# A change to a kernel

A Trainium2 kernel in Tile for eight cores. Each change is traced through the code before it is run; then its result is given, and at the end why.

## The inputs

From the reference program:

~~~python
kernel_name = 'mk_xattn_ffn_d1_seqx_r2_c2380f'
_drawn_inputs = setup_float32
def setup_float32(seed: int=0):
    np.random.seed(seed)
    _w = jnp.asarray
    def _rec_inputs():
        import jax
        import jax.numpy as jnp
        _rk = jax.random.key(0)
        x = -0.0003929 + 0.9999 * jax.random.normal(jax.random.fold_in(_rk, 1), (8, 512, 2048), jnp.float32)
        _lenS = 512 - jax.random.randint(jax.random.fold_in(_rk, 7), (8,), 0, max(1, 512 // 4) + 1, jnp.int32)
        _lenS2 = 512 - jax.random.randint(jax.random.fold_in(_rk, 8), (8,), 0, max(1, 512 // 4) + 1, jnp.int32)
        _ctx_4096P = jax.random.normal(jax.random.fold_in(_rk, 11), (8, 16, 2048), jnp.float32)
        _ctx_4096c = jax.random.dirichlet(jax.random.fold_in(_rk, 511), 0.3 * jnp.ones((16,), jnp.float32), (8, 512))
        _ctx_4096t = jnp.einsum('bsk,bkd->bsd', _ctx_4096c, _ctx_4096P)
        _ctx_4096t = _ctx_4096t * jax.lax.rsqrt(jnp.mean(jnp.square(_ctx_4096t)) + 1e-12) * 0.953939
        ctx_4096 = 2.81802e-05 + 1.00001 * (_ctx_4096t + 0.3 * jax.random.normal(jax.random.fold_in(_rk, 611), (8, 512, 2048), jnp.float32))
        return (x, ctx_4096)
    x, ctx_4096 = _rec_inputs()
    def _L0_xattn_setup():
        import jax, jax.numpy as jnp
        import numpy as np
        EMB_DIM = 256
        HEADS = 8
        key = jax.random.key(0)
        kq, kk, kv = jax.random.split(key, 3)
        B, C, N = (8, EMB_DIM, 2048)
        q = jax.random.normal(kq, (B, C, N), dtype=jnp.float32)
        k = jax.random.normal(kk, (B, C, N), dtype=jnp.float32)
        v = jax.random.normal(kv, (B, C, N), dtype=jnp.float32)
        return {'q': q, 'k': k, 'v': v}
    _L0_xattn_all = _L0_xattn_setup()
    _L0_xattn_in = {k: v for k, v in _L0_xattn_all.items() if k in ()}
    del _L0_xattn_all
    def _L0_ffn_setup():
        import jax, jax.numpy as jnp
        import numpy as np
        LORA_SCALE = 16.0 / jnp.sqrt(16.0)
        TOP_K = 2
        key = jax.random.key(0)
        k1, k2, k3, k4 = jax.random.split(key, 4)
        B_, S, D, O, E, R = (4, 1024, 2048, 2048, 4, 16)
        x = jax.random.normal(k1, (B_, S, D), dtype=jnp.float32)
        router_w = jax.random.normal(k2, (E, D), dtype=jnp.float32) * 0.02
        A = jax.random.normal(k3, (E, R, D), dtype=jnp.float32) * 0.02
        B = jax.random.normal(k4, (O,), dtype=jnp.float32)
        B = jax.random.normal(k4, (E, O, R), dtype=jnp.float32) * 0.02
        return {'x': x, 'router_w': router_w, 'A': A, 'B': B}
    _L0_ffn_all = _L0_ffn_setup()
    _L0_ffn_in = {k: v for k, v in _L0_ffn_all.items() if k in ('router_w', 'A', 'B')}
    del _L0_ffn_all
    return {'x': x, 'ctx_4096': ctx_4096, 'L0_ffn_router_w': _L0_ffn_in['router_w'], 'L0_ffn_A': _L0_ffn_in['A'], 'L0_ffn_B': _L0_ffn_in['B']}
def setup_float32(seed=0):
    import zlib
    import numpy as np
    out = dict(_drawn_inputs(seed))
    spreads = {}
    factors = {}
    for name, (base, spread) in spreads.items():
        noise = np.random.default_rng([zlib.crc32(name.encode()), seed]).standard_normal(out[name].shape)
        drawn = base * np.exp(spread * noise) if base else spread * noise
        out[name] = jnp.asarray(drawn.astype(out[name].dtype))
    for name, factor in factors.items():
        out[name] = (out[name] * factor).astype(out[name].dtype)
    return out
def setup_inputs():
    return {k: jnp.asarray(v).astype(jnp.bfloat16) for k, v in setup_float32(0).items()}
~~~

## The kernel

This version passes the check below.

~~~python
from concourse import mybir, bass
from concourse.libnrt import PhysicalAddress, get_dma_mask_from_physical, logical_to_physical_core_id
from concourse.masks import make_identity
BF = mybir.dt.bfloat16
F32 = mybir.dt.float32
OP = mybir.AluOpType
ACT = mybir.ActivationFunctionType
AX = mybir.AxisListType
P = 128
N = 2048
NB = 16
T = 4
E, R = 4, 16
ER = E * R
KW = E + ER
EPS = 1e-5
NSEM = 3
NWARM = 40
KPE = (0,)
def input_shard_spec():
    b = ("core_a", "core_b", "hbm")
    return {"x": (b, None, None), "ctx_4096": (b, None, None)}
def kernel(tc, ins, outs):
    nc = tc.nc
    xf = ins["x"].rearrange("a (t p) n -> (a t) p n", p=P)
    cf = ins["ctx_4096"].rearrange("a (t p) n -> (a t) p n", p=P)
    of = outs[0].rearrange("b (t p) n -> (b t) p n", p=P)
    V, S, G, PE = nc.vector, nc.scalar, nc.gpsimd, nc.tensor
    with (
        tc.sbuf_pool(name="const", bufs=1) as const,
        tc.sbuf_pool(name="io", bufs=1) as io,
        tc.sbuf_pool(name="work", bufs=2) as work,
        tc.sbuf_pool(name="small", bufs=3) as small,
        tc.psum_pool(name="ps_tp", bufs=2) as ps_tp,
        tc.psum_pool(name="ps_mm", bufs=3) as ps_mm,
        tc.psum_pool(name="ps_kv", bufs=1) as ps_kv,
        tc.psum_pool(name="ps_ga", bufs=1) as ps_ga,
        tc.psum_pool(name="ps_pj", bufs=1) as ps_pj,
    ):
        I32 = mybir.dt.int32
        xt = [io.tile([P, N], BF, name=f"x{t}") for t in range(T)]
        xT = [io.tile([P, NB, P], BF, name=f"xT{t}") for t in range(T)]
        cT = [io.tile([P, NB, P], BF, name=f"cT{t}") for t in range(T)]
        ct = [None] * T
        ot = xt
        recv = [[io.tile([P, N], BF, name=f"recv{r}_{t}") if r else None for t in range(T)] for r in range(8)]
        def load_x(t):
            nc.sync.dma_start(out=xt[t][:], in_=xf[t])
        def load_c(t):
            ct[t] = work.tile([P, N], BF, name="c")
            nc.sync.dma_start(out=ct[t][:], in_=cf[t])
        def load_xT(t):
            nc.sync.dma_start_transpose(out=xT[t][:], in_=xf[t])
        def load_cT(t):
            nc.sync.dma_start_transpose(out=cT[t][:], in_=cf[t])
        nc.sync.dma_start(out=xt[0][:, 0:1024], in_=xf[0][:, 0:1024])
        nc.sync.dma_start(out=xt[0][:, 1024:2048], in_=xf[0][:, 1024:2048])
        load_c(0)
        wrow = work.tile([P, N], BF, name="ekT")
        nc.sync.dma_start(out=wrow[0:E, :], in_=ins["L0_ffn_router_w"][:, :])
        nc.sync.dma_start(out=wrow[E:KW, :], in_=ins["L0_ffn_A"].rearrange("e r n -> (e r) n"))
        load_cT(0)
        load_xT(0)
        bnat = work.tile([P, E, N // P, R], BF, name="aT4", bufs=1)
        nc.sync.dma_start(out=bnat[:], in_=ins["L0_ffn_B"].rearrange("e (p j) r -> p e j r", p=P))
        load_xT(1)
        load_x(1)
        load_c(1)
        load_cT(1)
        for t in (2, 3):
            load_xT(t)
            load_cT(t)
        for t in (2, 3):
            load_x(t)
            load_c(t)
        ident = const.tile([P, P], BF, name="ident")
        make_identity(nc, ident[:])
        mhalf = const.tile([P, 1], F32, name="mhalf")
        G.memset(mhalf[:], -0.5)
        ones = const.tile([P, P], BF, name="ones")
        G.memset(ones[:], 1.0)
        mxn = [const.tile([P, P], BF, name=f"mxn{i}") for i in range(4)]
        gmp = [const.tile([P, P], BF, name=f"gm{i}") for i in range(2)]
        for m in mxn + gmp:
            G.memset(m[:], 0.0)
        sel = const.tile([P, 8, 2, 64], BF, name="sel")
        G.tensor_copy(
            out=sel[:],
            in_=ident[:, 0:16].rearrange("p (j g) -> p j g", g=2).unsqueeze(3).to_broadcast([P, 8, 2, 64]),
        )
        ones_bd = const.tile([P, P], BF, name="ones_bd")
        G.memset(ones_bd[:], 0.0)
        G.memset(ones_bd[0:64, 0:64], 1.0)
        G.memset(ones_bd[64:128, 64:128], 1.0)
        ones2 = const.tile([P, 2], BF, name="ones2")
        G.memset(ones2[:], 0.0)
        G.memset(ones2[0:64, 0:1], 1.0)
        G.memset(ones2[64:128, 1:2], 1.0)
        invn = const.tile([P, 1], BF, name="invn")
        G.memset(invn[:], 1.0 / N)
        GW = KW + 1
        wc = const.tile([P, NB, GW], BF, name="wc")
        G.memset(wc[:, :, KW:GW], 1.0 / N)
        l8 = [const.tile([P, 8], F32, name=f"l8_{i}") for i in range(2)]
        for i in range(2):
            G.memset(l8[i][:], -3.0e38)
        bT = const.tile([P, N], BF, name="bT")
        G.memset(bT[ER:P, :], 0.0)
        sumw = const.tile([P, KW], F32, name="sumw")
        bjer = const.tile([P, NB, E, R], BF, name="bjer")
        G.tensor_copy(out=bjer[:], in_=bnat[:].rearrange("p e j r -> p j e r"))
        def warmup(n):
            wu = ps_mm.tile([P, 512], F32, name="mm")
            for i in range(n):
                PE.matmul(wu[:, 0:P], lhsT=ident[:], rhs=ident[:], start=True, stop=True)
        def weights_w():
            for h in range(2):
                wp = ps_mm.tile([P, 8, P], BF, name="mm")
                for j in range(8):
                    PE.transpose(wp[:, j, 0:KW], wrow[0:KW, (h * 8 + j) * P : (h * 8 + j + 1) * P], ident[0:KW, 0:KW])
                S.copy(wc[:, h * 8 : h * 8 + 8, 0:KW], wp[:, :, 0:KW])
        def weights_b():
            sp = ps_pj.tile([P, 512], F32, name="pj")
            for j in range(NB):
                PE.matmul(sp[:, 0:KW], lhsT=ones[:], rhs=wc[:, j, 0:KW], start=(j == 0), stop=(j == NB - 1))
            S.copy(sumw[:], sp[:, 0:KW])
            bTv = bT[:].rearrange("k (p j) -> k j p", j=NB)
            for h in range(2):
                bp = ps_mm.tile([P, 8, P], BF, name="mm")
                for j in range(8):
                    PE.transpose(bp[0:ER, j, :], bjer[:, h * 8 + j].rearrange("p e r -> p (e r)"), ident[:])
                S.copy(bTv[0:ER, h * 8 : h * 8 + 8, :], bp[0:ER])
        class St:
            pass
        def moments(ga, sx, w):
            dg = small.tile([P, P], F32, name="dg", bufs=2)
            ss = small.tile([P, 1], F32, name="ss")
            V.scalar_tensor_tensor(out=dg[:], in0=ga, scalar=1.0 / N, in1=ident[:], op0=OP.mult, op1=OP.mult, accum_out=ss[:])
            nmean = small.tile([P, 1], F32, name="nmean", bufs=5)
            V.tensor_scalar(out=nmean[:], in0=sx, scalar1=-1.0, scalar2=None, op0=OP.mult)
            V.scalar_tensor_tensor(out=w, in0=sx, scalar=nmean[:], in1=ss[:], op0=OP.mult, op1=OP.add)
            V.tensor_scalar(out=w, in0=w, scalar1=0.0, scalar2=EPS, op0=OP.max, op1=OP.add)
            return nmean
        def rsqrt(w):
            y = small.tile([P, 1], F32, name="y")
            u = small.tile([P, 1], F32, name="u")
            hw = small.tile([P, 1], F32, name="hw")
            yi = y[:].bitcast(I32)
            V.tensor_scalar(out=yi, in0=w[:].bitcast(I32), scalar1=1, scalar2=None, op0=OP.logical_shift_right)
            V.tensor_scalar(out=hw[:], in0=w[:], scalar1=-0.5, scalar2=None, op0=OP.mult)
            V.tensor_scalar(out=yi, in0=yi, scalar1=-1, scalar2=0x5F3759DF, op0=OP.mult, op1=OP.add)
            for i in range(2):
                V.scalar_tensor_tensor(out=u[:], in0=y[:], scalar=y[:], in1=hw[:], op0=OP.mult, op1=OP.mult)
                V.scalar_tensor_tensor(out=y[:], in0=u[:], scalar=1.5, in1=y[:], op0=OP.add, op1=OP.mult)
            return y
        wln = const.tile([P, T], F32, name="wln")
        rln = const.tile([P, T], F32, name="rln")
        def st_bn(d):
            x = xt[d.t]
            st = small.tile([P, 4, V.BN_STATS_DIM], F32, name="st", bufs=1)
            for k in range(4):
                V.bn_stats(out=st[:, k, :], in_=x[:, k * 512 : (k + 1) * 512])
            d.mv = small.tile([P, V.BN_AGGR_DIM], F32, name="mv")
            V.bn_aggr(out=d.mv[:], in_=st[:])
            V.tensor_scalar(out=wln[:, d.t : d.t + 1], in0=d.mv[:, 1:2], scalar1=EPS, scalar2=None, op0=OP.add)
        def st_stats(d):
            t = d.t
            ga = ps_ga.tile([P, 512], F32, name="ga")
            pj = ps_pj.tile([P, 512], F32, name="pj")
            for b in range(NB):
                PE.matmul(ga[:, 0:P], lhsT=xT[t][:, b], rhs=xT[t][:, b], start=(b == 0), stop=(b == NB - 1))
                PE.matmul(pj[:, 0:1], lhsT=xT[t][:, b], rhs=invn[:], start=(b == 0), stop=(b == NB - 1))
            d.nmean = moments(ga[:, 0:P], pj[:, 0:1], wln[:, t : t + 1])
        def st_pow(lo, hi):
            G.tensor_tensor(out=rln[:, lo:hi], in0=wln[:, lo:hi], in1=mhalf[:].to_broadcast([P, hi - lo]), op=OP.pow)
        def st_q0(d):
            x = xt[d.t]
            V.tensor_scalar(out=x[:], in0=x[:], scalar1=d.mv[:, 0:1], scalar2=rln[:, d.t : d.t + 1], op0=OP.subtract, op1=OP.mult)
        def st_q(d):
            x, rstd = xt[d.t], rln[:, d.t : d.t + 1]
            nb = small.tile([P, 1], F32, name="nb")
            V.tensor_tensor(out=nb[:], in0=d.nmean[:], in1=rstd, op=OP.mult)
            for h in range(4):
                hs = slice(h * 512, (h + 1) * 512)
                S.activation(x[:, hs], x[:, hs], ACT.Identity, bias=nb[:], scale=rstd)
        def st_km1(d):
            c = ct[d.t]
            d.m1 = work.tile([P, 1024], BF, name="m1", bufs=1)
            V.tensor_tensor(out=d.m1[:, 0:1024], in0=c[:, 0:1024], in1=c[:, 1024:2048], op=OP.max)
        def st_km2(d):
            m1 = d.m1
            V.tensor_tensor(out=m1[:, 0:512], in0=m1[:, 0:512], in1=m1[:, 512:1024], op=OP.max)
            V.tensor_tensor(out=m1[:, 0:256], in0=m1[:, 0:256], in1=m1[:, 256:512], op=OP.max)
            km = small.tile([P, 1], F32, name="km")
            V.tensor_reduce(out=km[:], in_=m1[:, 0:256], axis=AX.X, op=OP.max, negate=True)
            d.dk = small.tile([P, P], BF, name="dk")
            V.tensor_scalar(out=d.dk[:], in0=ident[:], scalar1=km[:], scalar2=None, op0=OP.mult)
        def st_qmax(d, h):
            if h == 0:
                d.mT = [None, None]
            d.mT[h] = small.tile([P, P], BF, name=f"mT{h}")
            mx = mxn[(d.t % 2) * 2 + h]
            tp = ps_tp.tile([P, 8, P], BF, name="tp")
            for j in range(8):
                b = h * 8 + j
                PE.transpose(tp[:, j, :], xt[d.t][:, b * P : (b + 1) * P], ident[:])
            V.tensor_reduce(
                out=mx[:, 0:16].rearrange("p (j g) -> p j g", g=2),
                in_=tp[:].rearrange("p j (g c) -> p j g c", g=2),
                axis=AX.X, op=OP.max, negate=True,
            )
            PE.transpose(tp[:, 0, :], mx[:], ident[:])
            S.copy(d.mT[h][:], tp[:, 0, :])
        def st_ek(d):
            t = d.t
            d.kvp = kv = ps_kv.tile([P, 512], F32, name="kv")
            d.ekT = ekT = work.tile([P, NB, P], BF, name="ekT")
            if t in KPE:
                for k in range(4):
                    bs = slice(k * 4, (k + 1) * 4)
                    kp = ps_mm.tile([P, 512], F32, name="mm")
                    PE.matmul(kp[:], lhsT=ident[:], rhs=cT[t][:, bs, :], start=True, stop=False)
                    PE.matmul(kp[:], lhsT=ones[:], rhs=d.dk[:].unsqueeze(1).to_broadcast([P, 4, P]), start=False, stop=True)
                    S.activation(ekT[:, bs, :], kp[:].rearrange("p (j c) -> p j c", c=P), ACT.Exp)
            else:
                PE.matmul(kv[:, 384:512], lhsT=ones[:], rhs=d.dk[:], start=True, stop=True)
                mB = small.tile([P, P], BF, name="mB", bufs=2)
                S.copy(mB[:], kv[:, 384:512])
                for h in range(2):
                    bs = slice(h * 8, (h + 1) * 8)
                    V.tensor_tensor(
                        out=ekT[:, bs, :], in0=cT[t][:, bs, :], in1=mB[:].unsqueeze(1).to_broadcast([P, 8, P]), op=OP.add
                    )
                    S.activation(ekT[:, bs, :], ekT[:, bs, :], ACT.Exp)
        def st_kv(d):
            t, kv, ekT = d.t, d.kvp, d.ekT
            for b in range(NB):
                PE.matmul(kv[:, 0:P], lhsT=ekT[:, b, :], rhs=cT[t][:, b, :], start=(b == 0), stop=(b == NB - 1))
            for b in range(NB):
                PE.matmul(kv[:, P : P + 1], lhsT=ekT[:, b, :], rhs=ones[:, 0:1], start=(b == 0), stop=(b == NB - 1))
            kr = small.tile([P, 1], F32, name="kr")
            V.reciprocal(kr[:], kv[:, P : P + 1])
            d.kvs = small.tile([P, P], BF, name="kvs")
            V.scalar_tensor_tensor(out=d.kvs[:], in0=kv[:, 0:P], scalar=kr[:], in1=ones_bd[:], op0=OP.mult, op1=OP.mult)
        def st_sub(d):
            q = xt[d.t]
            for k in range(4):
                cs = slice(k * 512, (k + 1) * 512)
                sp = ps_mm.tile([P, 512], F32, name="mm")
                PE.matmul(sp[:], lhsT=ident[:], rhs=q[:, cs], start=True, stop=False)
                for j in range(4):
                    b = k * 4 + j
                    PE.matmul(
                        sp[:, j * P : (j + 1) * P],
                        lhsT=sel[:, b % 8].rearrange("p g c -> p (g c)"),
                        rhs=d.mT[b // 8][:], start=False, stop=(j == 3),
                    )
                S.activation(q[:, cs], sp[:], ACT.Exp)
        def st_attn(d):
            t, e = d.t, xt[d.t]
            rx = [None, None]
            aT = [None] * 4
            def sums(h):
                sc_ps = d.kvp[:, 256 + h * 16 : 272 + h * 16]
                for j in range(8):
                    b = h * 8 + j
                    PE.matmul(sc_ps[:, j * 2 : j * 2 + 2], lhsT=e[:, b * P : (b + 1) * P], rhs=ones2[:], start=True, stop=True)
                rx[h] = small.tile([P, 16], F32, name="rx")
                V.reciprocal(rx[h][:], sc_ps)
            def attn(k):
                ap = ps_mm.tile([P, 512], F32, name="mm")
                for j in range(4):
                    b = k * 4 + j
                    PE.matmul(ap[:, j * P : (j + 1) * P], lhsT=e[:, b * P : (b + 1) * P], rhs=d.kvs[:], start=True, stop=True)
                r0 = (k % 2) * 8
                aT[k] = work.tile([P, 4, P], BF, name="aT", bufs=4)
                V.tensor_tensor(
                    out=aT[k][:].rearrange("p b (g c) -> p (b g) c", g=2),
                    in0=ap[:].rearrange("p (b c) -> p b c", c=64),
                    in1=rx[k // 2][:, r0 : r0 + 8].unsqueeze(2).to_broadcast([P, 8, 64]), op=OP.mult,
                )
            def resid(k):
                bs = slice(k * 4, (k + 1) * 4)
                xp = ps_mm.tile([P, 512], F32, name="mm")
                PE.matmul(xp[:], lhsT=ident[:], rhs=aT[k][:], start=True, stop=False)
                PE.matmul(xp[:], lhsT=ident[:], rhs=xT[t][:, bs, :], start=False, stop=True)
                S.copy(xT[t][:, bs, :], xp[:].rearrange("p (j c) -> p j c", c=P))
            sums(0)
            attn(0)
            attn(1)
            sums(1)
            resid(0)
            attn(2)
            resid(1)
            attn(3)
            resid(2)
            resid(3)
        def st_gram(d):
            t = d.t
            d.ga = ps_ga.tile([P, 512], F32, name="ga")
            d.pj = ps_pj.tile([P, 512], F32, name="pj")
            for b in range(NB):
                PE.matmul(d.ga[:, 0:P], lhsT=xT[t][:, b], rhs=xT[t][:, b], start=(b == 0), stop=(b == NB - 1))
                PE.matmul(d.pj[:, 0:GW], lhsT=xT[t][:, b], rhs=wc[:, b, :], start=(b == 0), stop=(b == NB - 1))
        def st_gates1(d):
            pj = d.pj
            w = small.tile([P, 1], F32, name="w")
            nmean = moments(d.ga[:, 0:P], pj[:, KW:GW], w[:])
            l = l8[d.t % 2]
            V.scalar_tensor_tensor(out=l[:, 0:E], in0=sumw[:, 0:E], scalar=nmean[:], in1=pj[:, 0:E], op0=OP.mult, op1=OP.add)
            d.r2 = r2 = rsqrt(w)
            d.top = top = small.tile([P, 8], F32, name="top")
            V.max(out=top[:], in_=l[:])
            ntop = small.tile([P, 1], F32, name="ntop")
            V.scalar_tensor_tensor(out=ntop[:], in0=top[:, 0:1], scalar=-1.0, in1=r2[:], op0=OP.mult, op1=OP.mult)
            d.eg = small.tile([P, E], F32, name="eg")
            S.activation(d.eg[:], l[:, 0:E], ACT.Exp, bias=ntop[:], scale=r2[:])
            d.hm = small.tile([P, ER], F32, name="hm", bufs=2)
            V.scalar_tensor_tensor(out=d.hm[:], in0=sumw[:, E:KW], scalar=nmean[:], in1=pj[:, E:KW], op0=OP.mult, op1=OP.add)
        def st_gates2(d):
            l = l8[d.t % 2]
            g = small.tile([P, E], F32, name="g")
            gs = small.tile([P, 1], F32, name="gs")
            V.scalar_tensor_tensor(
                out=g[:], in0=l[:, 0:E], scalar=d.top[:, 1:2], in1=d.eg[:], op0=OP.is_ge, op1=OP.mult, accum_out=gs[:]
            )
            sc = small.tile([P, 1], F32, name="sc")
            V.reciprocal(sc[:], gs[:])
            V.scalar_tensor_tensor(out=sc[:], in0=d.r2[:], scalar=4.0, in1=sc[:], op0=OP.mult, op1=OP.mult)
            gm = gmp[d.t % 2]
            V.scalar_tensor_tensor(
                out=gm[:, 0:ER].rearrange("p (e r) -> p e r", e=E),
                in0=d.hm[:].rearrange("p (e r) -> p e r", e=E), scalar=sc[:],
                in1=g[:].unsqueeze(2).to_broadcast([P, E, R]), op0=OP.mult, op1=OP.mult,
            )
            gp = d.pj[:, 256:320].bitcast(BF)
            PE.transpose(gp, gm[:], ident[:])
            d.gT = small.tile([P, P], BF, name="gT")
            S.copy(d.gT[:], gp)
        def st_out(d):
            t = d.t
            for k in range(4):
                cs = slice(k * 512, (k + 1) * 512)
                fp = ps_tp.tile([P, 512], F32, name="tp")
                PE.matmul(fp[:], lhsT=d.gT[:], rhs=bT[:, cs], start=True, stop=False)
                for j in range(4):
                    PE.matmul(fp[:, j * P : (j + 1) * P], lhsT=xT[t][:, k * 4 + j], rhs=ident[:], start=False, stop=(j == 3))
                S.copy(ot[t][:, cs], fp[:])
        ds = []
        for t in range(T):
            d = St()
            d.t = t
            ds.append(d)
        with tc.manual_schedule(engines={mybir.EngineType.DVE}):
            warmup(NWARM)
            weights_w()
            st_bn(ds[0])
            st_pow(0, 1)
            st_km1(ds[0])
            st_q0(ds[0])
            st_km2(ds[0])
            st_qmax(ds[0], 0)
            st_qmax(ds[0], 1)
            st_ek(ds[0])
            st_sub(ds[0])
            st_km1(ds[1])
            st_km2(ds[1])
            st_kv(ds[0])
            st_stats(ds[1])
            st_pow(1, 2)
            st_attn(ds[0])
            weights_b()
            st_gram(ds[0])
            st_q(ds[1])
            for t in range(T):
                nx = ds[t + 1] if t + 1 < T else None
                if nx:
                    st_ek(nx)
                st_gates1(ds[t])
                if nx:
                    st_qmax(nx, 0)
                st_gates2(ds[t])
                if nx:
                    st_qmax(nx, 1)
                    if t + 2 < T:
                        st_km1(ds[t + 2])
                        st_km2(ds[t + 2])
                    st_kv(nx)
                    st_sub(nx)
                    if t == 0:
                        st_stats(ds[2])
                        st_stats(ds[3])
                        st_pow(2, 4)
                    if t + 2 < T:
                        st_q(ds[t + 2])
                    st_out(ds[t])
                    st_attn(nx)
                    st_gram(nx)
                else:
                    st_out(ds[t])
        shared = [recv[r][t][:] for r in range(1, 8) for t in range(T)]
        groups = [[1], [2, 3], [4, 5, 6, 7]]
        with tc.collective(replica_groups=[list(range(8))], shared_outs=shared, sems=NSEM * T) as cc:
            for arm in tc.SwitchCoreId([mybir.EngineType.Pool, mybir.EngineType.SP], n=512):
                rank = arm.logical % 8
                if rank == 0:
                    cc.wait_entry_barrier(synchronizes=shared)
                    for t in range(T):
                        nc.sync.dma_start(out=of[t], in_=ot[t][:])
                        for gi, grp in enumerate(groups):
                            n = 0
                            for r in grp:
                                src = logical_to_physical_core_id(arm.logical + r, arm.node_id_4, trn_type="TRN2")
                                n += get_dma_mask_from_physical(src, arm.pa.phys).bit_count()
                            cc.wait_inc(cc.sems[t * NSEM + gi], n, acquire=[recv[r][t][:] for r in grp])
                            for r in grp:
                                nc.sync.dma_start(out=of[r * T + t], in_=recv[r][t][:])
                else:
                    dphys = logical_to_physical_core_id(arm.logical - rank, arm.node_id_4, trn_type="TRN2")
                    dst = PhysicalAddress.from_phys(dphys)
                    mask = get_dma_mask_from_physical(arm.pa.phys, dphys)
                    gi = next(i for i, grp in enumerate(groups) if rank in grp)
                    for t in range(T):
                        cc.remote_dma(
                            recv[rank][t][:], ot[t][:], remote_sem=cc.sems[t * NSEM + gi],
                            pid=dst.pnc, routing_id=dst.rid, dma_engine_mask=mask,
                        )
~~~

## The check

Each version is built for the chip and then run in the instruction-level simulator with its race detector on. The run must end, and the outputs must be finite and agree with the reference within bounds. A version can fail by a data race, a semaphore race, a deadlock, NaN or inf, wrong values, a read of memory that it has not written, or a refusal by the build. The simulator fills memory that was never written with NaN and refuses most reads of bytes that still belong to an earlier tile. Tile gives a tile its slot at its first write; tiles of one tag take their slots in the order in which the code first writes them, while other ready work may be reordered; a deadlock over slots is found when the kernel is built.

## Change 1, to the kernel above

~~~diff
--- before.py
+++ after.py
@@ -1,4 +1,4 @@
-from concourse import mybir, bass
+from concourse import mybir
 from concourse.libnrt import PhysicalAddress, get_dma_mask_from_physical, logical_to_physical_core_id
 from concourse.masks import make_identity
 BF = mybir.dt.bfloat16
@@ -16,7 +16,6 @@
 EPS = 1e-5
 NSEM = 3
 NWARM = 40
-KPE = (0,)
 def input_shard_spec():
     b = ("core_a", "core_b", "hbm")
     return {"x": (b, None, None), "ctx_4096": (b, None, None)}
@@ -46,33 +45,27 @@
         recv = [[io.tile([P, N], BF, name=f"recv{r}_{t}") if r else None for t in range(T)] for r in range(8)]
         def load_x(t):
             nc.sync.dma_start(out=xt[t][:], in_=xf[t])
-        def load_c(t):
-            ct[t] = work.tile([P, N], BF, name="c")
-            nc.sync.dma_start(out=ct[t][:], in_=cf[t])
         def load_xT(t):
             nc.sync.dma_start_transpose(out=xT[t][:], in_=xf[t])
         def load_cT(t):
             nc.sync.dma_start_transpose(out=cT[t][:], in_=cf[t])
         nc.sync.dma_start(out=xt[0][:, 0:1024], in_=xf[0][:, 0:1024])
         nc.sync.dma_start(out=xt[0][:, 1024:2048], in_=xf[0][:, 1024:2048])
-        load_c(0)
+        load_cT(0)
         wrow = work.tile([P, N], BF, name="ekT")
         nc.sync.dma_start(out=wrow[0:E, :], in_=ins["L0_ffn_router_w"][:, :])
         nc.sync.dma_start(out=wrow[E:KW, :], in_=ins["L0_ffn_A"].rearrange("e r n -> (e r) n"))
-        load_cT(0)
+        load_xT(1)
         load_xT(0)
-        bnat = work.tile([P, E, N // P, R], BF, name="aT4", bufs=1)
+        load_x(1)
+        load_cT(1)
+        bnat = work.tile([P, E, N // P, R], BF, name="bnat", bufs=1)
         nc.sync.dma_start(out=bnat[:], in_=ins["L0_ffn_B"].rearrange("e (p j) r -> p e j r", p=P))
-        load_xT(1)
-        load_x(1)
-        load_c(1)
-        load_cT(1)
-        for t in (2, 3):
-            load_xT(t)
-            load_cT(t)
-        for t in (2, 3):
-            load_x(t)
-            load_c(t)
+        load_xT(2)
+        load_cT(2)
+        load_x(2)
+        load_xT(3)
+        load_cT(3)
         ident = const.tile([P, P], BF, name="ident")
         make_identity(nc, ident[:])
         mhalf = const.tile([P, 1], F32, name="mhalf")
@@ -119,11 +112,11 @@
                 for j in range(8):
                     PE.transpose(wp[:, j, 0:KW], wrow[0:KW, (h * 8 + j) * P : (h * 8 + j + 1) * P], ident[0:KW, 0:KW])
                 S.copy(wc[:, h * 8 : h * 8 + 8, 0:KW], wp[:, :, 0:KW])
-        def weights_b():
             sp = ps_pj.tile([P, 512], F32, name="pj")
             for j in range(NB):
                 PE.matmul(sp[:, 0:KW], lhsT=ones[:], rhs=wc[:, j, 0:KW], start=(j == 0), stop=(j == NB - 1))
             S.copy(sumw[:], sp[:, 0:KW])
+        def weights_b():
             bTv = bT[:].rearrange("k (p j) -> k j p", j=NB)
             for h in range(2):
                 bp = ps_mm.tile([P, 8, P], BF, name="mm")
@@ -141,18 +134,16 @@
             V.scalar_tensor_tensor(out=w, in0=sx, scalar=nmean[:], in1=ss[:], op0=OP.mult, op1=OP.add)
             V.tensor_scalar(out=w, in0=w, scalar1=0.0, scalar2=EPS, op0=OP.max, op1=OP.add)
             return nmean
-        def rsqrt(w):
-            y = small.tile([P, 1], F32, name="y")
+        def rsqrt(w, y):
             u = small.tile([P, 1], F32, name="u")
             hw = small.tile([P, 1], F32, name="hw")
-            yi = y[:].bitcast(I32)
-            V.tensor_scalar(out=yi, in0=w[:].bitcast(I32), scalar1=1, scalar2=None, op0=OP.logical_shift_right)
-            V.tensor_scalar(out=hw[:], in0=w[:], scalar1=-0.5, scalar2=None, op0=OP.mult)
+            yi = y.bitcast(I32)
+            V.tensor_scalar(out=yi, in0=w.bitcast(I32), scalar1=1, scalar2=None, op0=OP.logical_shift_right)
+            V.tensor_scalar(out=hw[:], in0=w, scalar1=-0.5, scalar2=None, op0=OP.mult)
             V.tensor_scalar(out=yi, in0=yi, scalar1=-1, scalar2=0x5F3759DF, op0=OP.mult, op1=OP.add)
             for i in range(2):
-                V.scalar_tensor_tensor(out=u[:], in0=y[:], scalar=y[:], in1=hw[:], op0=OP.mult, op1=OP.mult)
-                V.scalar_tensor_tensor(out=y[:], in0=u[:], scalar=1.5, in1=y[:], op0=OP.add, op1=OP.mult)
-            return y
+                V.scalar_tensor_tensor(out=u[:], in0=y, scalar=y, in1=hw[:], op0=OP.mult, op1=OP.mult)
+                V.scalar_tensor_tensor(out=y, in0=u[:], scalar=1.5, in1=y, op0=OP.add, op1=OP.mult)
         wln = const.tile([P, T], F32, name="wln")
         rln = const.tile([P, T], F32, name="rln")
         def st_bn(d):
@@ -166,11 +157,11 @@
         def st_stats(d):
             t = d.t
             ga = ps_ga.tile([P, 512], F32, name="ga")
-            pj = ps_pj.tile([P, 512], F32, name="pj")
             for b in range(NB):
                 PE.matmul(ga[:, 0:P], lhsT=xT[t][:, b], rhs=xT[t][:, b], start=(b == 0), stop=(b == NB - 1))
-                PE.matmul(pj[:, 0:1], lhsT=xT[t][:, b], rhs=invn[:], start=(b == 0), stop=(b == NB - 1))
-            d.nmean = moments(ga[:, 0:P], pj[:, 0:1], wln[:, t : t + 1])
+            for b in range(NB):
+                PE.matmul(ga[:, P : P + 1], lhsT=xT[t][:, b], rhs=invn[:], start=(b == 0), stop=(b == NB - 1))
+            d.nmean = moments(ga[:, 0:P], ga[:, P : P + 1], wln[:, t : t + 1])
         def st_pow(lo, hi):
             G.tensor_tensor(out=rln[:, lo:hi], in0=wln[:, lo:hi], in1=mhalf[:].to_broadcast([P, hi - lo]), op=OP.pow)
         def st_q0(d):
@@ -180,126 +171,124 @@
             x, rstd = xt[d.t], rln[:, d.t : d.t + 1]
             nb = small.tile([P, 1], F32, name="nb")
             V.tensor_tensor(out=nb[:], in0=d.nmean[:], in1=rstd, op=OP.mult)
-            for h in range(4):
-                hs = slice(h * 512, (h + 1) * 512)
-                S.activation(x[:, hs], x[:, hs], ACT.Identity, bias=nb[:], scale=rstd)
+            V.tensor_scalar(out=x[:, 0:1024], in0=x[:, 0:1024], scalar1=rstd, scalar2=nb[:], op0=OP.mult, op1=OP.add)
+            S.activation(x[:, 1024:2048], x[:, 1024:2048], ACT.Identity, bias=nb[:], scale=rstd)
         def st_km1(d):
-            c = ct[d.t]
-            d.m1 = work.tile([P, 1024], BF, name="m1", bufs=1)
-            V.tensor_tensor(out=d.m1[:, 0:1024], in0=c[:, 0:1024], in1=c[:, 1024:2048], op=OP.max)
+            c = cT[d.t]
+            d.m1 = work.tile([P, 8, P], BF, name="m1", bufs=1)
+            V.tensor_tensor(out=d.m1[:], in0=c[:, 0:8], in1=c[:, 8:16], op=OP.max)
         def st_km2(d):
             m1 = d.m1
-            V.tensor_tensor(out=m1[:, 0:512], in0=m1[:, 0:512], in1=m1[:, 512:1024], op=OP.max)
-            V.tensor_tensor(out=m1[:, 0:256], in0=m1[:, 0:256], in1=m1[:, 256:512], op=OP.max)
+            V.tensor_tensor(out=m1[:, 0:4], in0=m1[:, 0:4], in1=m1[:, 4:8], op=OP.max)
+            V.tensor_tensor(out=m1[:, 0:2], in0=m1[:, 0:2], in1=m1[:, 2:4], op=OP.max)
+            V.tensor_tensor(out=m1[:, 0:1], in0=m1[:, 0:1], in1=m1[:, 1:2], op=OP.max)
+        def st_km3(d, host):
+            kp = host.kvp[:, 320:384].bitcast(BF)
+            PE.transpose(kp, d.m1[:, 0], ident[:])
             km = small.tile([P, 1], F32, name="km")
-            V.tensor_reduce(out=km[:], in_=m1[:, 0:256], axis=AX.X, op=OP.max, negate=True)
+            V.tensor_reduce(out=km[:], in_=kp, axis=AX.X, op=OP.max, negate=True)
             d.dk = small.tile([P, P], BF, name="dk")
             V.tensor_scalar(out=d.dk[:], in0=ident[:], scalar1=km[:], scalar2=None, op0=OP.mult)
-        def st_qmax(d, h):
+        def st_mB(d, host):
+            PE.matmul(host.kvp[:, 384:512], lhsT=ones[:], rhs=d.dk[:], start=True, stop=True)
+            d.mB = small.tile([P, P], BF, name="mB", bufs=2)
+            S.copy(d.mB[:], host.kvp[:, 384:512])
+        def st_qT(d, h):
             if h == 0:
-                d.mT = [None, None]
+                d.mT, d.tp = [None, None], [None, None]
             d.mT[h] = small.tile([P, P], BF, name=f"mT{h}")
-            mx = mxn[(d.t % 2) * 2 + h]
-            tp = ps_tp.tile([P, 8, P], BF, name="tp")
+            d.tp[h] = ps_tp.tile([P, 8, P], BF, name="tp")
             for j in range(8):
                 b = h * 8 + j
-                PE.transpose(tp[:, j, :], xt[d.t][:, b * P : (b + 1) * P], ident[:])
+                PE.transpose(d.tp[h][:, j, :], xt[d.t][:, b * P : (b + 1) * P], ident[:])
+        def st_mx(d, h):
+            mx = mxn[(d.t % 2) * 2 + h]
             V.tensor_reduce(
                 out=mx[:, 0:16].rearrange("p (j g) -> p j g", g=2),
-                in_=tp[:].rearrange("p j (g c) -> p j g c", g=2),
+                in_=d.tp[h][:].rearrange("p j (g c) -> p j g c", g=2),
                 axis=AX.X, op=OP.max, negate=True,
             )
-            PE.transpose(tp[:, 0, :], mx[:], ident[:])
-            S.copy(d.mT[h][:], tp[:, 0, :])
+        def st_mT(d, h):
+            mx = mxn[(d.t % 2) * 2 + h]
+            PE.transpose(d.tp[h][:, 0, :], mx[:], ident[:])
+            S.copy(d.mT[h][:], d.tp[h][:, 0, :])
+        def st_kvp(d):
+            d.kvp = ps_kv.tile([P, 512], F32, name="kv")
+            d.ekT = work.tile([P, NB, P], BF, name="ekT")
+        def st_ek_pe(d, k):
+            bs = slice(k * 4, (k + 1) * 4)
+            kp = ps_mm.tile([P, 512], F32, name="mm")
+            PE.matmul(kp[:], lhsT=ident[:], rhs=cT[d.t][:, bs, :], start=True, stop=False)
+            PE.matmul(kp[:], lhsT=ones[:], rhs=d.dk[:].unsqueeze(1).to_broadcast([P, 4, P]), start=False, stop=True)
+            S.activation(d.ekT[:, bs, :], kp[:].rearrange("p (j c) -> p j c", c=P), ACT.Exp)
         def st_ek(d):
-            t = d.t
-            d.kvp = kv = ps_kv.tile([P, 512], F32, name="kv")
-            d.ekT = ekT = work.tile([P, NB, P], BF, name="ekT")
-            if t in KPE:
-                for k in range(4):
-                    bs = slice(k * 4, (k + 1) * 4)
-                    kp = ps_mm.tile([P, 512], F32, name="mm")
-                    PE.matmul(kp[:], lhsT=ident[:], rhs=cT[t][:, bs, :], start=True, stop=False)
-                    PE.matmul(kp[:], lhsT=ones[:], rhs=d.dk[:].unsqueeze(1).to_broadcast([P, 4, P]), start=False, stop=True)
-                    S.activation(ekT[:, bs, :], kp[:].rearrange("p (j c) -> p j c", c=P), ACT.Exp)
-            else:
-                PE.matmul(kv[:, 384:512], lhsT=ones[:], rhs=d.dk[:], start=True, stop=True)
-                mB = small.tile([P, P], BF, name="mB", bufs=2)
-                S.copy(mB[:], kv[:, 384:512])
-                for h in range(2):
-                    bs = slice(h * 8, (h + 1) * 8)
-                    V.tensor_tensor(
-                        out=ekT[:, bs, :], in0=cT[t][:, bs, :], in1=mB[:].unsqueeze(1).to_broadcast([P, 8, P]), op=OP.add
-                    )
-                    S.activation(ekT[:, bs, :], ekT[:, bs, :], ACT.Exp)
+            for h in range(2):
+                bs = slice(h * 8, (h + 1) * 8)
+                V.tensor_tensor(
+                    out=d.ekT[:, bs, :], in0=cT[d.t][:, bs, :], in1=d.mB[:].unsqueeze(1).to_broadcast([P, 8, P]), op=OP.add
+                )
+                S.activation(d.ekT[:, bs, :], d.ekT[:, bs, :], ACT.Exp)
         def st_kv(d):
             t, kv, ekT = d.t, d.kvp, d.ekT
             for b in range(NB):
                 PE.matmul(kv[:, 0:P], lhsT=ekT[:, b, :], rhs=cT[t][:, b, :], start=(b == 0), stop=(b == NB - 1))
             for b in range(NB):
                 PE.matmul(kv[:, P : P + 1], lhsT=ekT[:, b, :], rhs=ones[:, 0:1], start=(b == 0), stop=(b == NB - 1))
+        def st_kvs(d):
             kr = small.tile([P, 1], F32, name="kr")
-            V.reciprocal(kr[:], kv[:, P : P + 1])
+            V.reciprocal(kr[:], d.kvp[:, P : P + 1])
             d.kvs = small.tile([P, P], BF, name="kvs")
-            V.scalar_tensor_tensor(out=d.kvs[:], in0=kv[:, 0:P], scalar=kr[:], in1=ones_bd[:], op0=OP.mult, op1=OP.mult)
-        def st_sub(d):
+            V.scalar_tensor_tensor(out=d.kvs[:], in0=d.kvp[:, 0:P], scalar=kr[:], in1=ones_bd[:], op0=OP.mult, op1=OP.mult)
+        def st_sub(d, k):
             q = xt[d.t]
-            for k in range(4):
-                cs = slice(k * 512, (k + 1) * 512)
-                sp = ps_mm.tile([P, 512], F32, name="mm")
-                PE.matmul(sp[:], lhsT=ident[:], rhs=q[:, cs], start=True, stop=False)
-                for j in range(4):
-                    b = k * 4 + j
-                    PE.matmul(
-                        sp[:, j * P : (j + 1) * P],
-                        lhsT=sel[:, b % 8].rearrange("p g c -> p (g c)"),
-                        rhs=d.mT[b // 8][:], start=False, stop=(j == 3),
-                    )
-                S.activation(q[:, cs], sp[:], ACT.Exp)
-        def st_attn(d):
-            t, e = d.t, xt[d.t]
-            rx = [None, None]
-            aT = [None] * 4
-            def sums(h):
-                sc_ps = d.kvp[:, 256 + h * 16 : 272 + h * 16]
-                for j in range(8):
-                    b = h * 8 + j
-                    PE.matmul(sc_ps[:, j * 2 : j * 2 + 2], lhsT=e[:, b * P : (b + 1) * P], rhs=ones2[:], start=True, stop=True)
-                rx[h] = small.tile([P, 16], F32, name="rx")
-                V.reciprocal(rx[h][:], sc_ps)
-            def attn(k):
-                ap = ps_mm.tile([P, 512], F32, name="mm")
-                for j in range(4):
-                    b = k * 4 + j
-                    PE.matmul(ap[:, j * P : (j + 1) * P], lhsT=e[:, b * P : (b + 1) * P], rhs=d.kvs[:], start=True, stop=True)
-                r0 = (k % 2) * 8
-                aT[k] = work.tile([P, 4, P], BF, name="aT", bufs=4)
-                V.tensor_tensor(
-                    out=aT[k][:].rearrange("p b (g c) -> p (b g) c", g=2),
-                    in0=ap[:].rearrange("p (b c) -> p b c", c=64),
-                    in1=rx[k // 2][:, r0 : r0 + 8].unsqueeze(2).to_broadcast([P, 8, 64]), op=OP.mult,
+            cs = slice(k * 512, (k + 1) * 512)
+            sp = ps_mm.tile([P, 512], F32, name="mm")
+            PE.matmul(sp[:], lhsT=ident[:], rhs=q[:, cs], start=True, stop=False)
+            for j in range(4):
+                b = k * 4 + j
+                PE.matmul(
+                    sp[:, j * P : (j + 1) * P],
+                    lhsT=sel[:, b % 8].rearrange("p g c -> p (g c)"),
+                    rhs=d.mT[b // 8][:], start=False, stop=(j == 3),
                 )
-            def resid(k):
-                bs = slice(k * 4, (k + 1) * 4)
-                xp = ps_mm.tile([P, 512], F32, name="mm")
-                PE.matmul(xp[:], lhsT=ident[:], rhs=aT[k][:], start=True, stop=False)
-                PE.matmul(xp[:], lhsT=ident[:], rhs=xT[t][:, bs, :], start=False, stop=True)
-                S.copy(xT[t][:, bs, :], xp[:].rearrange("p (j c) -> p j c", c=P))
-            sums(0)
-            attn(0)
-            attn(1)
-            sums(1)
-            resid(0)
-            attn(2)
-            resid(1)
-            attn(3)
-            resid(2)
-            resid(3)
-        def st_gram(d):
+            S.activation(q[:, cs], sp[:], ACT.Exp)
+        def st_sums(d, h):
+            if h == 0:
+                d.rx, d.aT = [None, None], [None] * 4
+            sc_ps = d.kvp[:, 256 + h * 16 : 272 + h * 16]
+            e = xt[d.t]
+            for j in range(8):
+                b = h * 8 + j
+                PE.matmul(sc_ps[:, j * 2 : j * 2 + 2], lhsT=e[:, b * P : (b + 1) * P], rhs=ones2[:], start=True, stop=True)
+            d.rx[h] = small.tile([P, 16], F32, name="rx")
+        def st_rx(d, h):
+            V.reciprocal(d.rx[h][:], d.kvp[:, 256 + h * 16 : 272 + h * 16])
+        def st_attn(d, k):
+            e = xt[d.t]
+            ap = ps_mm.tile([P, 512], F32, name="mm")
+            for j in range(4):
+                b = k * 4 + j
+                PE.matmul(ap[:, j * P : (j + 1) * P], lhsT=e[:, b * P : (b + 1) * P], rhs=d.kvs[:], start=True, stop=True)
+            r0 = (k % 2) * 8
+            d.aT[k] = work.tile([P, 4, P], BF, name="aT", bufs=4)
+            V.tensor_tensor(
+                out=d.aT[k][:].rearrange("p b (g c) -> p (b g) c", g=2),
+                in0=ap[:].rearrange("p (b c) -> p b c", c=64),
+                in1=d.rx[k // 2][:, r0 : r0 + 8].unsqueeze(2).to_broadcast([P, 8, 64]), op=OP.mult,
+            )
+        def st_resid(d, k):
             t = d.t
-            d.ga = ps_ga.tile([P, 512], F32, name="ga")
-            d.pj = ps_pj.tile([P, 512], F32, name="pj")
-            for b in range(NB):
+            bs = slice(k * 4, (k + 1) * 4)
+            xp = ps_mm.tile([P, 512], F32, name="mm")
+            PE.matmul(xp[:], lhsT=ident[:], rhs=xT[t][:, bs, :], start=True, stop=False)
+            PE.matmul(xp[:], lhsT=ident[:], rhs=d.aT[k][:], start=False, stop=True)
+            S.copy(xT[t][:, bs, :], xp[:].rearrange("p (j c) -> p j c", c=P))
+        def st_gram(d, k):
+            t = d.t
+            if k == 0:
+                d.ga = ps_ga.tile([P, 512], F32, name="ga")
+                d.pj = ps_pj.tile([P, 512], F32, name="pj")
+            for b in range(k * 4, k * 4 + 4):
                 PE.matmul(d.ga[:, 0:P], lhsT=xT[t][:, b], rhs=xT[t][:, b], start=(b == 0), stop=(b == NB - 1))
                 PE.matmul(d.pj[:, 0:GW], lhsT=xT[t][:, b], rhs=wc[:, b, :], start=(b == 0), stop=(b == NB - 1))
         def st_gates1(d):
@@ -308,7 +297,8 @@
             nmean = moments(d.ga[:, 0:P], pj[:, KW:GW], w[:])
             l = l8[d.t % 2]
             V.scalar_tensor_tensor(out=l[:, 0:E], in0=sumw[:, 0:E], scalar=nmean[:], in1=pj[:, 0:E], op0=OP.mult, op1=OP.add)
-            d.r2 = r2 = rsqrt(w)
+            d.r2 = r2 = small.tile([P, 1], F32, name="r2")
+            rsqrt(w[:], r2[:])
             d.top = top = small.tile([P, 8], F32, name="top")
             V.max(out=top[:], in_=l[:])
             ntop = small.tile([P, 1], F32, name="ntop")
@@ -333,71 +323,133 @@
                 in0=d.hm[:].rearrange("p (e r) -> p e r", e=E), scalar=sc[:],
                 in1=g[:].unsqueeze(2).to_broadcast([P, E, R]), op0=OP.mult, op1=OP.mult,
             )
+        def st_gT(d):
             gp = d.pj[:, 256:320].bitcast(BF)
-            PE.transpose(gp, gm[:], ident[:])
+            PE.transpose(gp, gmp[d.t % 2][:], ident[:])
             d.gT = small.tile([P, P], BF, name="gT")
             S.copy(d.gT[:], gp)
-        def st_out(d):
+        def st_out(d, k):
             t = d.t
-            for k in range(4):
-                cs = slice(k * 512, (k + 1) * 512)
-                fp = ps_tp.tile([P, 512], F32, name="tp")
-                PE.matmul(fp[:], lhsT=d.gT[:], rhs=bT[:, cs], start=True, stop=False)
-                for j in range(4):
-                    PE.matmul(fp[:, j * P : (j + 1) * P], lhsT=xT[t][:, k * 4 + j], rhs=ident[:], start=False, stop=(j == 3))
-                S.copy(ot[t][:, cs], fp[:])
+            cs = slice(k * 512, (k + 1) * 512)
+            fp = ps_tp.tile([P, 512], F32, name="tp")
+            PE.matmul(fp[:], lhsT=d.gT[:], rhs=bT[:, cs], start=True, stop=False)
+            for j in range(4):
+                PE.matmul(fp[:, j * P : (j + 1) * P], lhsT=xT[t][:, k * 4 + j], rhs=ident[:], start=False, stop=(j == 3))
+            S.copy(ot[t][:, cs], fp[:])
         ds = []
         for t in range(T):
             d = St()
             d.t = t
             ds.append(d)
-        with tc.manual_schedule(engines={mybir.EngineType.DVE}):
+        def attention(d, mid):
+            st_kvs(d)
+            st_rx(d, 0)
+            st_attn(d, 0)
+            st_attn(d, 1)
+            mid()
+            st_resid(d, 0)
+            st_rx(d, 1)
+            st_attn(d, 2)
+            st_resid(d, 1)
+            st_attn(d, 3)
+            st_gram(d, 0)
+            st_resid(d, 2)
+            st_gram(d, 1)
+            st_resid(d, 3)
+        ENG = mybir.EngineType
+        with tc.manual_schedule(engines={ENG.DVE, ENG.PE, ENG.Activation}):
+            d0, d1, d2, d3 = ds
             warmup(NWARM)
+            st_bn(d0)
+            st_pow(0, 1)
+            st_kvp(d0)
             weights_w()
-            st_bn(ds[0])
-            st_pow(0, 1)
-            st_km1(ds[0])
-            st_q0(ds[0])
-            st_km2(ds[0])
-            st_qmax(ds[0], 0)
-            st_qmax(ds[0], 1)
-            st_ek(ds[0])
-            st_sub(ds[0])
-            st_km1(ds[1])
-            st_km2(ds[1])
-            st_kv(ds[0])
-            st_stats(ds[1])
+            st_km1(d0)
+            st_q0(d0)
+            st_km2(d0)
+            st_qT(d0, 0)
+            st_qT(d0, 1)
+            st_km3(d0, d0)
+            st_mx(d0, 0)
+            st_ek_pe(d0, 0)
+            st_ek_pe(d0, 1)
+            st_mT(d0, 0)
+            st_ek_pe(d0, 2)
+            st_mx(d0, 1)
+            st_ek_pe(d0, 3)
+            st_sub(d0, 0)
+            st_sub(d0, 1)
+            st_mT(d0, 1)
+            st_kv(d0)
+            st_sub(d0, 2)
+            st_stats(d1)
             st_pow(1, 2)
-            st_attn(ds[0])
+            st_sums(d0, 0)
+            st_sub(d0, 3)
+            st_sums(d0, 1)
+            def mid0():
+                st_q(d1)
+            attention(d0, mid0)
+            st_km1(d1)
+            st_km2(d1)
+            st_km3(d1, d0)
+            st_mB(d1, d0)
             weights_b()
-            st_gram(ds[0])
-            st_q(ds[1])
+            st_gram(d0, 2)
+            st_gram(d0, 3)
             for t in range(T):
-                nx = ds[t + 1] if t + 1 < T else None
-                if nx:
-                    st_ek(nx)
-                st_gates1(ds[t])
-                if nx:
-                    st_qmax(nx, 0)
-                st_gates2(ds[t])
-                if nx:
-                    st_qmax(nx, 1)
-                    if t + 2 < T:
-                        st_km1(ds[t + 2])
-                        st_km2(ds[t + 2])
-                    st_kv(nx)
-                    st_sub(nx)
+                d = ds[t]
+                n = ds[t + 1] if t + 1 < T else None
+                m = ds[t + 2] if t + 2 < T else None
+                if n:
+                    st_kvp(n)
+                    st_ek(n)
+                    st_qT(n, 0)
+                    st_qT(n, 1)
+                st_gates1(d)
+                if n:
+                    st_mx(n, 0)
+                    st_mT(n, 0)
+                    st_kv(n)
+                st_gates2(d)
+                if n:
+                    st_sub(n, 0)
+                    st_sub(n, 1)
+                st_gT(d)
+                if n:
+                    st_mx(n, 1)
+                    st_mT(n, 1)
+                    if m:
+                        st_km1(m)
+                    st_sums(n, 0)
+                st_out(d, 0)
+                st_out(d, 1)
+                if n:
+                    st_sub(n, 2)
+                    st_sub(n, 3)
+                st_out(d, 2)
+                st_out(d, 3)
+                if n:
+                    st_sums(n, 1)
                     if t == 0:
-                        st_stats(ds[2])
-                        st_stats(ds[3])
-                        st_pow(2, 4)
-                    if t + 2 < T:
-                        st_q(ds[t + 2])
-                    st_out(ds[t])
-                    st_attn(nx)
-                    st_gram(nx)
-                else:
-                    st_out(ds[t])
+                        st_stats(d2)
+                        st_pow(2, 3)
+                        load_x(3)
+                    if t == 1:
+                        st_stats(d3)
+                        rsqrt(wln[:, 3:4], rln[:, 3:4])
+                    def mid():
+                        if m:
+                            st_km2(m)
+                            st_km3(m, n)
+                            st_mB(m, n)
+                    attention(n, mid)
+                    if t == 0:
+                        st_q(d2)
+                    if t == 1:
+                        st_q(d3)
+                    st_gram(n, 2)
+                    st_gram(n, 3)
         shared = [recv[r][t][:] for r in range(1, 8) for t in range(T)]
         groups = [[1], [2, 3], [4, 5, 6, 7]]
         with tc.collective(replica_groups=[list(range(8))], shared_outs=shared, sems=NSEM * T) as cc:
~~~

### Trace

**Step 1. Diff in order.**
- Imports and constants: `bass` and `KPE` go.
- Loads: `load_c` and tag "c" go. The transposing loads are reordered, "aT4" becomes "bnat", and `load_x(3)` moves into the loop.
- `weights_w` now also computes `sumw` through a pj tile.
- `rsqrt(w, y)` takes access patterns and writes into `y`.
- `st_stats` puts its sum in `ga[:, P : P + 1]`; pj is no longer used there.
- `st_q` is split between Vector and Scalar.
- `st_km1/2` fold `cT` into `m1 [P, 8, P]`. `st_km3` transposes into `host.kvp[:, 320:384]`. `st_mB` uses `host.kvp[:, 384:512]`.
- `st_qmax` is split into `st_qT`, `st_mx`, `st_mT`; `st_ek`, `st_sub`, `st_attn`, `st_gram` and `st_out` are cut into pieces.
- `moments` is unchanged; `r2` gets its own tag.
- The schedule is manual on DVE, PE and Activation. The collective is unchanged.

**Step 2. Names and loads.** No remaining line uses `bass.`, `KPE` or `load_c`. `ct` stays as an unused list. `cT` 0 to 3, `xT` 0 to 3, `xt[0]` (in halves), `xt[1]`, `xt[2]` and `xt[3]` are each loaded once. `xt[3]` is first read by `st_q(d3)` at t=1, and `load_x(3)` is written at t=0. All transposes issue from `nc.sync`, a single stream. Space shrinks by the two 4096-byte "c" slots.

**Step 3. Does the new row maximum equal the old one?** `cT[p, b, s]` is ctx row s, channel b·128+p. `m1[:, 0:8]` is max(c 0:8, c 8:16). Then 8→4→2→1 blocks: the last fold writes `m1[:, 0:1]` from `m1[:, 0:1]` and `m1[:, 1:2]`. Each in-place output coincides exactly with in0 and is disjoint from in1. `m1[:, 0]` is [128, 128] over (p, s); its transpose is (s, p), and the negated maximum over p gives −max for row s. The values are bf16 selections, so they are exact.

**Step 4. Is the kv bank shared safely?** The columns are 0:129 for kv, 256:288 for sums, 320:384 for kp (64 fp32 words = 128 bf16) and 384:512 for mB; none overlap. The Trainium skill's PSUM page says a start matmul clears written bits over the whole bank, not data, and that 2-byte transposes do the same. An open accumulation group would therefore be damaged. For d0: `st_km3(d0, d0)` precedes `st_kv(d0)`, whose two groups run one after the other. Then come `st_sums` as single start/stop matmuls, and later `st_km3(d1, d0)` and `st_mB(d1, d0)`. In the middle trip, `mid()` puts `st_km3(d2, d1)` before `st_rx(d1, 1)`. The sums in 272:288 survive, because only bits are cleared and no group there is open. PE and Vector touching this bank are ordered, since same-tile same-bank pairs on two engines are serialized.

**Step 5. Groups in ga and pj.** `st_stats` finishes 16 matmuls to `ga[:, 0:P]` before starting column 128, so the second start finds a closed group. `st_gram(d, 0..3)` keeps ga and pj groups open across other work. For d0 that work is `st_resid` (mm), `st_km3` and `st_mB` (kv) and `weights_b` (mm). Does anything in between take pj? The `sumw` matmuls would have, but they now sit in `weights_w`, before `st_gram(d0, 0)`. For d1 the stretch holds residuals and `st_q(d2)`. Start falls at b=0 and stop at b=15.

**Step 6. Slot cycles with three engines in code order.** A cycle needs an old tile with a use written in or after the new tile's first write.
- kv, one slot: d0's last uses are `st_km3(d1, d0)` and `st_mB(d1, d0)`, before the loop. d1's first write is `st_kv(d1)`, as `st_kvp` writes nothing. d1's last uses are in attention(d1); d2 writes at t=1.
- tp, two slots: `st_qT(n, 0)` and `(n, 1)` take both. `st_out(d, 0)` comes after `st_mT(n, 1)`, so both have been consumed in code order.
- ga, one slot: stats(d1), gram(d0), gates1(d0), stats(d2), gram(d1), gates1(d1), stats(d3), gram(d2), gram(d3), each read by Vector before the next.
- pj, one slot: `st_gT(d)` and its copy precede `st_gram(n, 0)`.
- mm, three slots: every tile's consumer is written in the same helper.
- m1, one slot: `st_km3(d2, d1)` at t=0 precedes `st_km1(d3)` at t=1.
- ekT, two slots: wrow, d0, d1, d2, d3; d1 follows wrow's last transposes, d2 follows `st_kv(d0)`.
- rx, three slots: the fourth first write, `st_rx(d1, 1)`, follows `st_attn(d0, 1)`. mB, two slots: d3's comes after `st_ek(d1)`. aT, four slots: d1's first follows all of d0's residuals.

Pool and SP work depends only on earlier writes, so no cycle is found.

**Step 7. Is anything consumed before its producer?** `sums(d, 0)` reads blocks 0 to 7, written by `st_sub` 0 and 1, which need `mT[0]`. `st_sub` 2 and 3 follow `st_mT(n, 1)`. `sums(d, 1)` follows `st_sub(·, 3)`. `st_attn(2)` follows `st_rx(d, 1)`. `st_gram(d, 0)` follows `st_resid(d, 0)`, gram 1 follows resid 1, and grams 2 and 3 follow resid 3. `st_stats` for d2 and d3 reads `xT` before attention(d2) or attention(d3) alters it. `st_resid` reads `xT` in the matmul whose result its copy writes back, so that order is a true dependency.

**Step 8. Normalization.** `st_q` Vector half: x·rstd + nb with nb = −mean·rstd, the same formula as the Scalar half; both scalars are fp32 [P, 1]. For d3, `rsqrt(wln[:, 3:4], rln[:, 3:4])` writes the column that `st_q(d3)` reads. Its bitcasts are 4-byte to 4-byte and two Newton passes remain. d2 uses `st_pow(2, 3)`, written before `st_q(d2)`.

**Step 9. Operand legality.** `st_km3` transposes bf16 into a bf16 view, 128 even contiguous elements starting at a word boundary, so each pair is an aligned word. Vector reads bf16 from PSUM there, with one PSUM input. `moments` takes at most one PSUM tensor in each instruction. Pool touches no PSUM.

**Step 10. Closures and last trip.** `mid` is called inside the iteration that defines it, so n and m are current. At t=2 m is None and nothing is prepared. At t=3 only gates, `st_gT` and four `st_out` pieces run. `st_out(d, k)` overwrites `xt[t]` after attention(d) finished reading it.

**Step 11. Weighing.** The riskiest access is `st_km3(m, n)` into the live kv bank before `st_rx(n, 1)`. It is closed by `kp = host.kvp[:, 320:384].bitcast(BF)`, disjoint from 272:288, with no group open. The next risk is a slot cycle under three ordered engines, and the per-tag walk finds none. The forecast is that the check will pass, with residual doubt on the builder's handling of the manual schedule.

Verdict before the run: it passes the check (chance of passing: 84 in 100).

### Result

The version passed the check.

## Why change 1 passed

A near version deadlocked:

~~~text
concourse.bass_interp.DeadlockException: Deadlock detected!
Tile ga_927 (needed by I-928, InstMatmult from kernel.py::161) is waiting for a slot of tag 'ga' (without tag= or offset=, a tile's tag is its name) of pool 'ps_ga' (bufs=1); all of that tag's slots are held by ga_881.
If the tiles on a line above must be live at the same time, raise bufs= for their tag or give some of them another tag.
Core 0, ins I-929, InstMatmult from kernel.py::161 deadlocked waiting for instruction I-928, InstMatmult from kernel.py::161 to start in instruction I-929
[cut]
~~~

From that version to this one:

~~~diff
--- before.py
+++ after.py
@@ -436,4 +436,7 @@
                         st_pow(2, 3)
                         load_x(3)
+                    if t == 1:
+                        st_stats(d3)
+                        rsqrt(wln[:, 3:4], rln[:, 3:4])
                     def mid():
                         if m:
@@ -448,7 +451,4 @@
                     st_gram(n, 2)
                     st_gram(n, 3)
-                    if t == 0:
-                        st_stats(d3)
-                        rsqrt(wln[:, 3:4], rln[:, 3:4])
         shared = [recv[r][t][:] for r in range(1, 8) for t in range(T)]
         groups = [[1], [2, 3], [4, 5, 6, 7]]
~~~

The change puts DVE, PE and Activation in code order, while `ps_ga` has `bufs=1`. `st_stats` and `st_gram` both take tag `ga`, so no cycle can arise if every `ga` tile is read out, in code order, before the next one is first written.

The tight spot is `st_stats(d3)`. Here it stands under `if t == 1:`, after `st_gates1(d)` has read d1's gram and before `attention(n, mid)` starts d2's with `st_gram(d, 0)`. The slot is free on both sides.

The near version called `st_stats(d3)` under `if t == 0:` after `st_gram(n, 3)`. There d1's gram tile is full, and its reader `st_gates1(d1)` comes only in the next iteration. PE would stop at the first matmul of the new tile. On DVE, `moments` of d3 waits for that matmul and stands ahead of `st_gates1(d1)`, so the slot is never released.

The message fits: `ga_927`, needed by matmult I-928, waits for a slot held by `ga_881`. That `ga_881` is d1's gram tile is likely, since the message gives no Python name. That a tag has `bufs` slots is in the message; that a slot is released only after the tile's last access is how Tile frees slots, and the order of the readers comes from the code's manual schedule.

The trace in hindsight. The forecast was right. Step 6 decided it: its `ga` sequence "gates1(d1), stats(d3), gram(d2)" recounts correctly against the loop, and is the order the near version broke. It did not single out `st_stats(d3)` as the critical placement, and step 11 ranked the kv bank first.

Step 4 is false in "In the middle trip, `mid()` puts `st_km3(d2, d1)`": that call belongs to t=0, the first of four trips; at t=1 it is `st_km3(d3, d2)`. The column argument holds for both.

The pass settles step 11's doubt about a slot cycle and about the builder's handling of the manual schedule. Behaviour on a chip: not run.

To carry over. When several engines are put in code order and a one-slot PSUM tag is shared by two stages, list that tag's first writes and last reads in code order across the loop boundary; a new tile first written before the previous one's reader closes a cycle when that reader stands behind work that waits for the new tile, as `st_gates1(d1)` stood behind `moments` of d3.
